# A change to a kernel

A Trainium2 kernel in raw Bass. Each change is traced through the code before it is run; then its result is given, and at the end why.

## The inputs

From the reference program:

~~~python
kernel_name = 'mk_prb_d1_jaxref_r4_85c1eb'
~~~

The reference program's inputs, by name, type and shape:

~~~text
L0_attn_x: float32 [4, 512, 512]
L0_attn_w_in: float32 [512, 2320]
L0_attn_conv_w: float32 [1280, 4]
L0_attn_conv_b: float32 [1280]
L0_attn_dt_bias: float32 [16]
L0_attn_A_log: float32 [16]
L0_attn_D: float32 [16]
L0_attn_norm_w: float32 [1024]
L0_attn_w_out: float32 [1024, 512]
L0_ffn_W1: float32 [2048, 512]
L0_ffn_W2: float32 [512, 2048]
L0_ffn_W3: float32 [2048, 512]
~~~

## The kernel

This version passes the check below. Parts that the changes do not touch are left out, as marked.

~~~python
import numpy as np
import concourse.bass as bass
from concourse import mybir
from contextlib import ExitStack
FP32, FP16, BF16, I32 = mybir.dt.float32, mybir.dt.float16, mybir.dt.bfloat16, mybir.dt.int32
ALU, ACT, AX = mybir.AluOpType, mybir.ActivationFunctionType, mybir.AxisListType
P = 128
NB, L, D = 4, 512, 512
KD = D // P
E, NH, HD, NS = 1024, 16, 64, 128
QE = E // P
CONV = E + 2 * NS
MC, MZ = CONV // P, E // P
TAPS = 4
NC = L // P
HF = 2048
JF = HF // P
# ... lines 18 to 20 left out
NT = MC + MZ + 2 * JF
PARTS, W2R = 5, 4
AHEAD = 3
FREE_BANK = 3
DT = 2 * E + 2 * NS
B_TILE, C_TILE = QE, QE + 1
CONV_ORDER = [B_TILE, C_TILE] + list(range(QE))
G0 = 4
# ... lines 29 to 49 stand in the diff
    "X": (3, 11, 18, 29),
    "S": (6, 12, 20, 27),
    "R": (8, 16, 24, 35),
    "E": (None, 6, 14, 22),
    "Y": (6, 14, 22, 32),
# ... lines 55 to 60 stand in the diff
def first_front():
    tokens = []
    for t in FIRST:
        head = t if t in ("G1S", "G1N") or not t[-1].isdigit() else t[:-1]
        i = 0 if head == t else int(t[-1])
        tokens.append(("C", B_TILE) if t == "B" else ("C", C_TILE) if t == "C" else (head, i))
    return tokens
def make_schedule(b):
    tiles = [(k, j) for j in range(JF) for k in "AU"] + [("G", j) for j in range(JF)]
# ... lines 70 to 74 left out
    else:
        for f in FRONT:
# ... lines 77 to 79 left out
            else:
                seq.append((f, (convs if f == "C" else gates).pop(0)))
            if seq[-1] == ("C", C_TILE):
                seq.append(("E", 0))
    steps = [(at if b else PREP_FIRST.get(kind, at), 0, (kind, b + 1)) for kind, at in PREP_AT.items() if b + 1 < NB]
# ... lines 85 to 90 left out
    for at, _, item in sorted(steps):
# ... lines 92 to 107 left out
    at = SCHEDULES[b].index(("T", 0))
# ... lines 109 to 135 left out
    for quad in range(4):
# ... lines 137 to 144 left out
        self.sem, self.per_batch, self.start = sem, per_batch, start
    def at(self, nb, i):
        assert nb * self.per_batch + self.start + i >= 0
        return nb * self.per_batch + (self.start + i + 1)
class Steps:
    def __init__(self, sem):
        self.sem, self.n = sem, 0
    def step(self, ins):
        ins.then_inc(self.sem, 1)
        self.n += 1
        return self.n
def build(nc, x, w_in, w_dt, w1, w3, w2, w_out, conv_w, conv_b, dt_bias, a_log, d_cols, norm_w, consts, out):
# ... lines 157 to 162 left out
    with ctx:
        def sb(name, shape, dt=FP32):
            return ctx.enter_context(nc.sbuf_tensor(name, shape, dt))
        def sem(name):
            return ctx.enter_context(nc.semaphore(name))
        con = sb("con", [P, 4 * P])
        ident, tri_le, tri_gt, ones = (con[:, i * P:(i + 1) * P] for i in range(4))
# ... lines 170 to 175 left out
        cw, cb = sb("cw", [P, MC, TAPS]), sb("cb", [P, MC])
# ... lines 177 to 180 left out
        row_sq = sb("row_sq", [P, 50])
        SQ_G0, SQ_G1, SQ_WO, SQ_Q, SQ_FREE, SQ_W2 = 0, 4, 9, 18, 34, 40
        nws = sb("nws", [P, QE])
        pool_mark, first = sb("pool_mark", [P, 1]), sb("first", [P, 1])
# ... lines 185 to 191 stand in the diff
            a = arena[:, used[0]:used[0] + words]
            used[0] += words
            return a if dt == FP32 else a.bitcast(dt)
        def cut(v, n):
            return v.rearrange("p (a b) -> p a b", a=n)
        def at(start, words):
            return arena[:, start:start + words]
        hid_at = used[0]
        hid_hi, hid_lo = cut(view(JF * L // 2, FP16), JF), cut(view(JF * L // 2, FP16), JF)
        XT = cut(view(MC * L), MC)
        gz = cut(view(MZ * L), MZ)
        csbc_at = used[0]
        csbc, Eb = cut(view(NH * P), NH), cut(view(NH * P), NH)
# ... lines 205 to 212 stand in the diff
        yl = cut(view(E // 2, FP16), QE)
        raw_at = used[0]
        raw = [cut(view(KD * P), KD) for _ in range(2)]
        parts = [view(KD * P, FP16) for _ in range(PARTS)]
        part_hi = [cut(v[:, 0:KD * P], KD) for v in parts]
        part_lo = [cut(v[:, KD * P:2 * KD * P], KD) for v in parts]
        tb = [view(L) for _ in range(2)]
        acc_at = used[0]
        acc = [view(L) for _ in range(2)]
        hs_at = used[0]
        hs = [view(L) for _ in range(2)]
        w2s_at = used[0]
        w2s = [cut(view(D, FP16), 2) for _ in range(W2R)]
        xraw_at = used[0]
        xraw = cut(view(NC * D), NC)
        racc_at = used[0]
        racc = cut(view(NC * D), NC)
        xr_at = used[0]
        xr = [view(D) for _ in range(2)]
# ... lines 232 to 239 left out
        TILE = KD * P
        CHUNK = 4 * TILE
# ... lines 242 to 246 left out
        sq_act = [at(a, CHUNK // 2).bitcast(BF16) for a in (xr_at, acc_at)]
# ... lines 248 to 259 left out
        def raw_load_view(quad, kind):
            if quad in (4, 7):
                return w2s_raw[:, kind]
            if quad == 6:
                return raw_pair if kind == 0 else hid_raw[:, :, 7]
            first = 5 if quad == 5 else 2 * quad
            return hid_raw[:, kind, first:first + 2]
        def front_raw(p):
            return raw[p] if p < 2 else staged[:, p - 2, :].rearrange("p (k m) -> p k m", k=KD)
        def raw_tile(p):
            if p < N_FRONT:
                return front_raw(p)
            quad, n = divmod(p - N_FRONT, 4)
            return raw_load_view(quad, n % 2)[:, n // 2].rearrange("p (k m) -> p k m", k=KD)
        ps = ctx.enter_context(nc.psum_tensor("ps", [P, 8 * L], FP32))
        def bank(i, n=1):
            return ps[:, i * L:(i + n) * L]
# ... lines 277 to 280 left out
        d_w2r = [sem(f"d_w2r{k}") for k in range(JF // 2)]
# ... lines 282 to 284 left out
        d_quad = [sem(f"d_quad{i}") for i in range(QUADS)]
# ... lines 286 to 290 left out
        sq_g0, sq_g1, sq_g1_pool, sq_g1_dve, sq_wo = (
            sem(n) for n in ("sq_g0", "sq_g1", "sq_g1_pool", "sq_g1_dve", "sq_wo"))
# ... lines 293 to 295 left out
        scale_g0, scale_g1, scale_13, scale_w2, scale_wo = (
            sem(n) for n in ("scale_g0", "scale_g1", "scale_13", "scale_w2", "scale_wo"))
        sq_quads, quad_sums, sq_w2_dve = sem("sq_quads"), sem("quad_sums"), sem("sq_w2_dve")
# ... lines 299 to 303 left out
        def signal(name, per_batch, start=0):
            signals.append(Signal(sem(name), per_batch, start))
            return signals[-1]
# ... lines 307 to 312 left out
        xt_done = signal("xt_done", MC, 1)
# ... lines 314 to 323 left out
        pe_tot = signal("pe_tot", NC)
# ... lines 325 to 343 left out
        sqr_ok = signal("sqr_ok", NC)
        mean_read = signal("mean_read", NC)
        yscl_ok = signal("yscl_ok", NC)
# ... lines 347 to 352 stand in the diff
        xh_ok = signal("xh_ok", NC)
        xl_ok = signal("xl_ok", NC)
        pe_dt = signal("pe_dt", 1)
# ... lines 356 to 359 left out
        dt_a = signal("dt_a", 1)
        pe_sums = signal("pe_sums", 1)
        pe_cst = signal("pe_cst", 1)
# ... lines 363 to 369 stand in the diff
        def weight_tile(key):
            kind, i = key
            return w1[i] if kind == "A" else w3[i]
# ... lines 373 to 376 left out
        def out_bank(c):
            return (bank(FREE_BANK), bank(FREE_BANK)) if c < NC - 1 else (bank(5), bank(5))
        block = ctx.enter_context(nc.Block())
        def quad_tile(quad, kind, n):
            return N_FRONT + 4 * quad + 2 * n + kind
        def load_raw(sp, quad, kind):
            if quad < 4:
                sp.wait_ge(w_lo.sem, w_lo.at(0, 8 * kind + 2 * quad + 3))
            elif quad == 5:
                sp.wait_ge(w_lo.sem, w_lo.at(0, quad_tile(3, kind, 0)))
            elif quad == 6:
                sp.wait_ge(w_lo.sem, w_lo.at(0, 1 if kind == 0 else quad_tile(3, 1, 1)))
            elif quad == 7:
                sp.wait_ge(w_lo.sem, w_lo.at(0, quad_tile(4, kind, 1)))
            src = (w1, w3)[kind]
            sp.dma_start(raw_load_view(quad, kind), src[2 * quad:2 * quad + 2].rearrange("n p c -> p n c")).then_inc(d_quad[quad], 16)
# ... lines 393 to 413 left out
        def _(sp):
# ... lines 415 to 419 left out
            for k, (lo, hi) in enumerate(G1_PIECES):
                sp.dma_start(staged[:, lo - 2:hi - 2, :], w_in[lo:hi].rearrange("n p c -> p n c")).then_inc(d_g1[k], 16)
# ... lines 422 to 426 left out
            for b in range(NB):
                for kind, i in SCHEDULES[b]:
# ... lines 429 to 444 left out
                    elif kind == "HL":
                        sp.wait_ge(esub_ok.sem, esub_ok.at(0, NC - 1))
                        for s in range(2):
                            sp.wait_ge(d_mid[s], 16 * (JF // 4))
# ... lines 449 to 464 left out
                    elif kind == "U" and i >= JF - W2R and b > 0:
                        if b == 1 and i == JF - W2R:
                            for s in range(W2R):
                                sp.wait_ge(d_w2st[s], 16 * (JF // W2R))
# ... lines 469 to 476 left out
        def three(out_ap, lhs, rhs, n):
            for i in range(n):
                for s, (a, c) in enumerate(((0, 0), (0, 1), (1, 0))):
                    ins = nc.tensor.matmul(out_ap, lhs(i, a), rhs(i, c), start=(i == 0 and s == 0),
# ... lines 481 to 484 left out
        def pe_transposes(pe, nb, quarters=range(NC)):
            for t in quarters:
# ... lines 487 to 494 left out
                for k in range(KD):
                    ins = nc.tensor.transpose(xt_bank(nb, t)[:, k * P:(k + 1) * P], xraw[:, t, k * P:(k + 1) * P], ident)
                ins.then_inc(pe_xt.sem, 1)
        def pe_dt_proj(pe, nb):
# ... lines 499 to 502 left out
            for t in range(NC):
                ins = three(bank(6)[:, t * NH:(t + 1) * NH], lambda k, a: xs[a][:, k, t * P:(t + 1) * P],
                            lambda k, c: ws[c][:, k, :], KD)
            ins.then_inc(pe_dt.sem, 1)
        def pe_cumsums(pe, nb):
# ... lines 508 to 510 left out
            nc.tensor.matmul(bank(7)[:, 2 * W4:3 * W4], ones, av, start=True, stop=True).then_inc(pe_sums.sem, 1)
            for t in range(NC):
                ins = nc.tensor.matmul(bank(6)[0:NH, t * P:(t + 1) * P], av[:, t * NH:(t + 1) * NH], tri_le,
                                       start=True, stop=True)
            ins.then_inc(pe_cst.sem, 1)
        def pe_norm(pe, lo, hi, done, start=True):
            nc.tensor.matmul(bank(FREE_BANK)[:, 0:hi - lo], ones, row_sq[:, lo:hi], start=start, stop=True).then_inc(done, 1)
        @block.tensor
        def _(pe):
# ... lines 520 to 532 left out
            for b in range(NB):
                def claim(key):
# ... lines 535 to 539 left out
                    elif bank_no >= 4 and b > 0:
                        pe.wait_ge(mamba_evac.sem, mamba_evac.at(b, -1))
                        if b == 1:
                            pe.wait_ge(evac.sem, evicted(0, ("H", JF - 1)))
                    return bank(bank_no)
                def project(key):
                    p = POS[b][key]
                    if b == 0 and p == 0:
                        to, terms = claim(key), ((part_hi[0], xh), (part_lo[0], xh), (part_hi[0], xl))
                        pe.wait_ge(xh_ok.sem, xh_ok.at(0, NC - 1))
                        pe.wait_ge(w_hi.sem, w_hi.at(0, 0))
                        for s, (w, v) in enumerate(terms):
# ... lines 552 to 555 left out
                            for k in range(KD):
                                ins = nc.tensor.matmul(to, w[:, k, :], v[:, k, :], start=(s == 0 and k == 0),
                                                       stop=(s == 2 and k == KD - 1))
                        ins.then_inc(tile_done.sem, 1)
# ... lines 560 to 564 left out
                    to = claim(key)
                    w = (part_hi[p % PARTS], part_lo[p % PARTS])
                    three(to, lambda k, a: w[a][:, k, :], lambda k, c: xs[c][:, k, :], KD).then_inc(tile_done.sem, 1)
                for kind, i in SCHEDULES[b]:
# ... lines 569 to 572 left out
                    elif kind == "G1N":
                        pe.wait_ge(scale_g0, 1)
                        pe.wait_ge(sq_g1, G1_ACT)
# ... lines 576 to 578 left out
                        for n in range(4):
                            nc.tensor.matmul(bank(FREE_BANK), ones16, sq_pool[0][:, n * TILE:(n + 1) * TILE], start=(n == 0),
                                             stop=False)
                        pe_norm(pe, SQ_G1, SQ_G1 + 4, norm_sums, start=False)
                    elif kind == "F":
# ... lines 584 to 589 left out
                        for n in range(2):
                            ins = nc.tensor.matmul(bank(6 + n), had_a, w2_raw[:, (2 * i + n) * D:(2 * i + n + 1) * D], start=True, stop=True)
                        ins.then_inc(f_done, 1)
                    elif kind == "QS":
                        if i == 0:
# ... lines 595 to 613 stand in the diff
                        if i == 0:
                            pe.wait_ge(scale_w2, 1)
                            pe.wait_ge(xdt_ok.sem, xdt_ok.at(0, NC - 1))
                        else:
                            pe.wait_ge(evac.sem, evicted(0, ("H", i - 1)))
# ... lines 619 to 625 stand in the diff
                        pe.wait_ge(xt_done.sem, xt_done.at(b, MC - 1))
                        if c == 0:
                            pe.wait_ge(evac.sem, evicted(b, last_in(b, 4, 5)))
# ... lines 629 to 635 left out
                        for q in range(QE):
                            ins = nc.tensor.transpose(bank(4, 2)[:, q * P:(q + 1) * P], XT[:, q, cols], ident)
                        ins.then_inc(pe_x.sem, 1)
# ... lines 639 to 641 left out
                    elif kind == "S":
                        pe.wait_ge(bs_ok.sem, bs_ok.at(b, c))
                        pe.wait_ge(gm_ok.sem, gm_ok.at(b, c))
                        if c > 0:
# ... lines 646 to 649 left out
                            for q in range(QE):
                                ins = nc.tensor.matmul(bank(6, 2)[:, q * P:(q + 1) * P], state[:, q * P:(q + 1) * P],
                                                       XT[:, C_TILE, cols], start=True, stop=True)
                            ins.then_inc(pe_off.sem, 1)
                        if c < NC - 1:
                            pe.wait_ge(xdec_ok.sem, xdec_ok.at(b, c))
                            for h in range(2):
                                ins = nc.tensor.matmul(bank(4 + h), Bs, Xdec[:, h * L:(h + 1) * L], start=True, stop=True)
                            ins.then_inc(pe_state.sem, 1)
                    elif kind == "Y":
# ... lines 660 to 662 left out
                        for h in range(NH):
                            r, q = HD * (h % 2), h // 2
                            ins = nc.tensor.matmul(bank(6, 2)[r:r + HD, q * P:(q + 1) * P], Xdt[:, h * HD:(h + 1) * HD],
                                                   Eb[:, h, :], start=True, stop=True)
                        ins.then_inc(pe_diag.sem, 1)
                    elif kind == "N":
                        pe.wait_ge(sq_ok.sem, sq_ok.at(b, c))
                        if c == 0:
                            pe.wait_ge(ffn_evac.sem, ffn_evac.at(b, FREE_BANK - NC))
                            if b == 0:
# ... lines 673 to 681 stand in the diff
                            pe.wait_ge(wo_l, QE)
                        pe.wait_ge(yl_ok.sem, yl_ok.at(b, c))
                        pe.wait_ge(mean_read.sem, mean_read.at(b, c))
                        ys = (yh, yl)
                        three(out_bank(c)[1], lambda q, a: ys[a][:, q, :], lambda q, d: wos[d][:, q, :], QE).then_inc(pe_wout.sem, 1)
                    elif kind == "G":
                        pe.wait_ge(hid_l.sem, hid_l.at(b, i))
                        if b == 0:
                            pe.wait_ge(evac.sem, evicted(0, ("H", i)))
                        else:
                            pe.wait_ge(d_w2s[i % W2R], ((b - 1) * (JF // W2R) + (i // W2R + 1)) * 16)
                        hw = (hid_hi, hid_lo)
                        for t in (0, FREE_BANK, 1, 2):
                            if i == 0 and t == FREE_BANK:
                                pe.wait_ge(mamba_evac.sem, mamba_evac.at(b, NC - 2))
                            elif i == 0:
                                pe.wait_ge(evac.sem, evicted(b, STREAMS[b][NT - 1]))
                            for s, (a, d) in enumerate(((0, 0), (0, 1), (1, 0))):
                                ins = nc.tensor.matmul(bank(t), hw[a][:, i, t * P:(t + 1) * P], w2s[i % W2R][:, d, :],
                                                       start=(i == 0 and s == 0), stop=(i == JF - 1 and s == 2),
                                                       skip_group_check=True)
                        ins.then_inc(w2_used.sem, 1)
                    elif kind == "XT":
                        pe.wait_ge(diag_read.sem, diag_read.at(b, NC - 1))
                        pe.wait_ge(mamba_evac.sem, mamba_evac.at(b, NC - 1))
# ... lines 707 to 743 left out
        def _(act):
# ... lines 745 to 754 left out
            def square(junk, w, column, done):
                nc.scalar.activation(junk, w, ACT.Square, accum_out=row_sq[:, column:column + 1]).then_inc(done, 1)
# ... lines 757 to 764 left out
            def split_hi(p):
                if p < N_FRONT:
                    act.wait_ge(scale_g0 if p < G0 else scale_g1, 1)
                else:
                    act.wait_ge(scale_13, SUMS_OF[(p - N_FRONT) // 4] + 1)
# ... lines 770 to 782 left out
            for k in range(1):
                act.wait_ge(d_g1[k], 16)
                act.wait_ge(sq_g0 if k == 0 else sq_g1, 3 if k == 0 else k)
                square(sq_act[0], staged[:, G1_PIECES[k][0] - 2:G1_PIECES[k][1] - 2, :].rearrange("p n c -> p (n c)"), SQ_G1 + k, sq_g1)
            for b in range(NB):
                def tanh_slot(key):
# ... lines 789 to 794 left out
                    if kind == "C":
                        act.wait_ge(xt_done.sem, xt_done.at(b, C_ORDER[i]))
# ... lines 797 to 799 left out
                def finish(key):
# ... lines 801 to 803 left out
                    if kind == "C":
                        n = C_ORDER[i]
                        act.wait_ge(tile_done.sem, tile_done.at(b, p))
                        act.wait_ge(xt_done.sem, xt_done.at(b, max(n - 2, -1)))
# ... lines 808 to 820 left out
                    if p > 0 and STREAMS[b][p - 1][0] == "C":
# ... lines 822 to 825 left out
                for kind, i in SCHEDULES[b]:
# ... lines 827 to 832 left out
                    elif kind == "G1S":
                        act.wait_ge(d_g1[1], 16)
                        act.wait_ge(sq_g1, 1)
# ... lines 836 to 855 stand in the diff
                        act.wait_ge(f_done, i + 1)
                        nc.scalar.activation(w2m[i % 2], bank(6, 2), ACT.Copy).then_inc(f_out_ok, 1)
                        if i % 2 == 0:
# ... lines 859 to 861 left out
                    elif kind == "H":
# ... lines 863 to 870 left out
                    elif kind == "WOQ":
# ... lines 872 to 874 left out
                        nc.scalar.activation(wo_junk, wo_raw[:, i, :], ACT.Square, scale=nw[:, i:i + 1],
                                             accum_out=row_sq[:, SQ_WO + i:SQ_WO + i + 1]).then_inc(sq_wo, 1)
                    elif kind == "WOH":
                        act.wait_ge(scale_wo, 1)
                        nc.scalar.activation(wo_hi[:, i, :], wo_raw[:, i, :], ACT.Copy, scale=nws[:, i:i + 1]).then_inc(wo_h, 1)
                    elif kind == "E":
                        if b == 0 and c == 0:
                            act.wait_ge(f_done, JF // 2)
                            act.wait_ge(sq_w2_dve, JF // 4)
                        elif b == 1 and c == 0:
                            act.wait_ge(h_done, JF)
# ... lines 886 to 889 left out
                        if c > 0:
                            act.wait_ge(t1_ok.sem, t1_ok.at(b, c - 2))
                            for r in range(2):
                                act.dma_start(ecsb[HD * r:HD * r + HD, :].rearrange("p (q l) -> p q l", q=QE),
# ... lines 894 to 900 stand in the diff
                        nc.scalar.activation(Bs, bank(6)[:, 0:P], ACT.Copy).then_inc(bs_ok.sem, 1)
                    elif kind == "X":
                        act.wait_ge(emin_ok.sem, emin_ok.at(b, c))
                        nc.scalar.activation(Eb, Eb, ACT.Exp).then_inc(eexp_ok.sem, 1)
                    elif kind == "S":
# ... lines 906 to 908 left out
                    elif kind == "Y":
                        if b == 0 and c == 0:
                            act.wait_ge(d_mid[0], 16 * (JF // 4))
                        act.wait_ge(ygate_ok.sem, ygate_ok.at(b, c))
                        nc.scalar.activation(t1, y, ACT.Square, accum_out=ssum).then_inc(sq_ok.sem, 1)
                    elif kind == "N":
                        act.wait_ge(yscl_ok.sem, yscl_ok.at(b, c))
                        act.wait_ge(pe_wout.sem, pe_wout.at(b, c - 1))
                        nc.scalar.activation(yh, y.rearrange("p (q l) -> p q l", q=QE), ACT.Copy, scale=yscl).then_inc(yh_ok.sem, 1)
# ... lines 918 to 926 left out
        def rsqrt(dve, steps, v, r, tmp, vh):
            k = steps.step(nc.vector.tensor_scalar(tmp.bitcast(I32), v.bitcast(I32), 1, None, ALU.logical_shift_right))
            steps.step(nc.vector.tensor_scalar(vh, v, -0.5, None, ALU.mult))
            dve.wait_ge(steps.sem, k)
            k = steps.step(nc.vector.tensor_scalar(r.bitcast(I32), tmp.bitcast(I32), -1, 0x5F3759DF, ALU.mult, ALU.add))
            for _ in range(3):
                dve.wait_ge(steps.sem, k)
                k = steps.step(nc.vector.tensor_tensor(tmp, r, r, ALU.mult))
                dve.wait_ge(steps.sem, k)
                k = steps.step(nc.vector.tensor_tensor(tmp, tmp, vh, ALU.mult))
                dve.wait_ge(steps.sem, k)
                k = steps.step(nc.vector.scalar_tensor_tensor(out=r, in0=tmp, scalar=1.5, in1=r, op0=ALU.add, op1=ALU.mult))
            dve.wait_ge(steps.sem, k)
# ... lines 940 to 964 left out
        def dve_dt(dve, steps, nb):
            dve.wait_ge(pe_dt.sem, pe_dt.at(nb, 0))
            nc.vector.scalar_tensor_tensor(out=heads(dr), in0=heads(bank(6)[:, 0:W4]), scalar=f_in[:, 0:1],
                                           in1=dtb[:].unsqueeze(1).to_broadcast([P, NC, NH]), op0=ALU.mult,
                                           op1=ALU.add).then_inc(dt_raw.sem, 1)
            dve.wait_ge(dt_exp.sem, dt_exp.at(nb, 0))
            nc.vector.tensor_scalar(du, de, 1.0, None, ALU.add).then_inc(dt_u.sem, 1)
# ... lines 972 to 984 left out
        def _(dve):
            steps = Steps(dve_steps)
            nc.vector.memset(row_sq[:], 2.0 ** -60).then_inc(guards, 1)
# ... lines 988 to 1001 left out
            for t in range(NC - 1):
                nc.vector.tensor_scalar(xraw[:, t, :], xraw[:, t, :], rstd[:, t:t + 1], nmr[:, t:t + 1], ALU.mult,
                                        ALU.add).then_inc(xn_dve, 1)
# ... lines 1005 to 1031 left out
            nc.vector.tensor_copy(ones16, ones).then_inc(ones16_ok, 1)
# ... lines 1033 to 1035 left out
            lo, hi = G1_PIECES[G1_DVE]
            w = staged[:, lo - 2:hi - 2, :].rearrange("p n c -> p (n c)")
            nc.vector.scalar_tensor_tensor(out=sq_pool[1][:, 0:(hi - lo) * TILE], in0=w, scalar=1.0, in1=w, op0=ALU.mult, op1=ALU.mult,
                                           accum_out=row_sq[:, SQ_G1 + 2:SQ_G1 + 3]).then_inc(sq_g1_dve, 1)
            for b in range(NB):
                def silu_conv(key):
                    n = TANH[b][key]
                    dve.wait_ge(tanh_ok.sem, tanh_ok.at(b, n))
                    nc.vector.scalar_tensor_tensor(out=XT[:, key[1], :], in0=tb[n % 2], scalar=1.0,
                                                   in1=acc[C_ORDER[key[1]] % 2], op0=ALU.add,
                                                   op1=ALU.mult).then_inc(xt_done.sem, 1)
                def finish(key):
# ... lines 1048 to 1051 left out
                    if kind == "C":
# ... lines 1053 to 1059 left out
                        for s in range(1, TAPS):
                            ins = nc.vector.scalar_tensor_tensor(out=a[:, s:L], in0=src[:, 0:L - s],
# ... lines 1062 to 1068 left out
                        ins.then_inc(evac.sem, 1)
                    elif kind == "Z":
                        dve.wait_ge(tanh_ok.sem, tanh_ok.at(b, tanh[key]))
                        nc.vector.scalar_tensor_tensor(out=gz[:, i, :], in0=tb[tanh[key] % 2], scalar=1.0, in1=src,
                                                       op0=ALU.add, op1=ALU.mult).then_inc(evac.sem, 1)
                    elif kind == "A":
                        dve.wait_ge(tanh_ok.sem, tanh_ok.at(b, tanh[key]))
                        dve.wait_ge(hid_l.sem, hid_l.at(b, max(i - 2, -1)))
                        nc.vector.scalar_tensor_tensor(out=hs[i % 2], in0=tb[tanh[key] % 2], scalar=1.0, in1=src,
                                                       op0=ALU.add, op1=ALU.mult).then_inc(evac.sem, 1)
# ... lines 1079 to 1085 left out
                for kind, i in SCHEDULES[b]:
                    c = i
                    if kind in WEIGHTS:
# ... lines 1089 to 1093 left out
                        if kind != "C" and p > 1 and STREAMS[b][p - 2][0] == "C":
                            silu_conv(STREAMS[b][p - 2])
                    elif kind == "G1S":
                        dve.wait_ge(norm_sums, 2)
                        to_scale(IN1, bank(FREE_BANK), ALU.add)
# ... lines 1099 to 1103 left out
                    elif kind == "F":
                        if i % 2 == 1:
                            dve.wait_ge(d_w2r[i], 16)
                            if i == 1:
                                dve.wait_ge(norm_sums, 2)
                            nc.vector.scalar_tensor_tensor(out=w2_junk, in0=w2_pair[i], scalar=1.0, in1=w2_pair[i], op0=ALU.mult,
                                                           op1=ALU.mult, accum_out=row_sq[:, SQ_W2 + i:SQ_W2 + i + 1]).then_inc(sq_w2_dve, 1)
# ... lines 1111 to 1120 stand in the diff
                                                ALU.mult).then_inc(scale_13, 1)
                    elif kind == "W2S":
                        quads = slice(W13, W13 + QUADS)
                        steps.step(nc.vector.tensor_reduce(out=top[:, 0:1], in_=scl[:, quads], axis=AX.X, op=ALU.min))
                        k = steps.step(nc.vector.tensor_reduce(out=top[:, 1:2], in_=inv[:, quads], axis=AX.X, op=ALU.max))
# ... lines 1126 to 1134 left out
                    elif kind == "H":
# ... lines 1136 to 1138 left out
                    elif kind == "WOS":
# ... lines 1140 to 1147 left out
                    elif kind == "T":
                        if b == 0 and c == 0:
                            dve.wait_ge(sq_w2, JF // 4)
# ... lines 1151 to 1166 left out
                    elif kind == "R":
                        if 0 < c < NC - 1:
                            dve.wait_ge(pe_state.sem, pe_state.at(b, c))
                            dve.wait_ge(sdec_ok.sem, sdec_ok.at(b, c - 1))
                            nc.vector.tensor_tensor(state, bank(4, 2), state, ALU.add).then_inc(state_ok.sem, 1)
                    elif kind == "Y":
# ... lines 1173 to 1177 left out
                        nc.vector.tensor_tensor(y, bank(6, 2), XD, ALU.add).then_inc(diag_read.sem, 1)
# ... lines 1179 to 1182 left out
                    elif kind == "Q":
                        dve.wait_ge(sq_ok.sem, sq_ok.at(b, c))
                        nc.vector.tensor_reduce(out=sqr, in_=t1.rearrange("p (q l) -> p l q", q=QE), axis=AX.X,
                                                op=ALU.add).then_inc(sqr_ok.sem, 1)
                    elif kind == "N":
                        dve.wait_ge(pe_tot.sem, pe_tot.at(b, c))
                        k = steps.step(nc.vector.tensor_copy(ytot, out_bank(c)[0][:, 0:1]))
                        dve.wait_ge(steps.sem, k)
                        k = steps.step(nc.vector.tensor_scalar(yhalf.bitcast(I32), ytot.bitcast(I32), 1, 0x3F800000,
                                                               ALU.logical_shift_right, ALU.bitwise_and))
                        dve.wait_ge(steps.sem, k)
                        nc.vector.tensor_scalar(yscl.bitcast(I32), yhalf.bitcast(I32), -1, 204 << 23, ALU.mult,
                                                ALU.add).then_inc(yscl_ok.sem, 1)
                        steps.step(nc.vector.tensor_scalar(yinv.bitcast(I32), yhalf.bitcast(I32), 1, 50 << 23, ALU.mult, ALU.add))
                    elif kind == "V":
                        y3 = y.rearrange("p (q l) -> p q l", q=QE)
                        dve.wait_ge(yh_ok.sem, yh_ok.at(b, c))
                        nc.vector.scalar_tensor_tensor(out=yl, in0=y3, scalar=yscl, in1=yh, op0=ALU.mult,
                                                       op1=ALU.subtract).then_inc(yl_ok.sem, 1)
# ... lines 1202 to 1213 stand in the diff
                            dve.wait_ge(d_out, b * (NC * 16) + 1)
                        nc.vector.scalar_tensor_tensor(out=racc[:, c, :], in0=out_bank(c)[1], scalar=row[:, 0:1], in1=xr[c % 2],
                                                       op0=ALU.mult, op1=ALU.add).then_inc(mamba_evac.sem, 1)
# ... lines 1217 to 1221 left out
                    elif kind == "DT":
                        dve_dt(dve, steps, i)
                    elif kind == "OUT":
                        dve.wait_ge(w2_used.sem, w2_used.at(b, JF - 1))
                        dve.wait_ge(mamba_evac.sem, mamba_evac.at(b, NC - 1))
                        for t in range(NC):
                            nc.vector.scalar_tensor_tensor(out=racc[:, t, :], in0=bank(t), scalar=f_w2[:, 0:1],
# ... lines 1229 to 1234 stand in the diff
                                    ALU.add).then_inc(xn_pool, 1)
            pool.wait_ge(d_g1[G1_POOL], 16)
            for n, tile in enumerate(range(*G1_PIECES[G1_POOL])):
                w = staged[:, tile - 2, :]
                nc.gpsimd.tensor_tensor(sq_pool[0][:, n * TILE:(n + 1) * TILE], w, w, ALU.mult).then_inc(sq_g1_pool, 1)
            for b in range(NB):
                for kind, i in SCHEDULES[b]:
# ... lines 1242 to 1245 left out
                    elif kind == "E":
                        pool.wait_ge(d_csbc, (b * NC + (c + 1)) * 16)
                        if b == 0 and c == 0:
                            pool.wait_ge(f_done, JF // 2)
                            pool.wait_ge(sq_w2, JF // 4)
                            pool.wait_ge(sq_w2_dve, JF // 4)
# ... lines 1252 to 1256 left out
                        nc.gpsimd.tensor_tensor(pool_mark[:], ones[:, 0:1], ones[:, 0:1], ALU.mult)
                        nc.gpsimd.tensor_scalar(Eb, Eb, 0.0, -3.0e38, ALU.min, ALU.max).then_inc(emin_ok.sem, 1)
                    elif kind == "T":
                        pool.wait_ge(xt_done.sem, xt_done.at(b, MC - 1))
                        if b == 0 and c == 0:
                            pool.wait_ge(d_mid[1], 16 * (JF // 4))
                        pool.wait_ge(diag_read.sem, diag_read.at(b, c - 1))
                        nc.gpsimd.tensor_tensor(XD.rearrange("p (q l) -> p q l", q=QE), XT[:, 0:QE, c * P:(c + 1) * P],
                                                dcol[:].unsqueeze(2).to_broadcast([P, QE, P]), ALU.mult).then_inc(xd_ok.sem, 1)
                        if c < NC - 1:
                            pool.wait_ge(xdt_ok.sem, xdt_ok.at(b, c))
# ... lines 1268 to 1273 stand in the diff
                        nc.gpsimd.tensor_tensor(XD, XD, t1, ALU.add).then_inc(t2_ok.sem, 1)
                        if c < NC - 1:
                            nc.gpsimd.tensor_tensor(state.rearrange("p (h d) -> p h d", h=NH), state.rearrange("p (h d) -> p h d", h=NH),
                                                    tot[:, c * NH:(c + 1) * NH].unsqueeze(2).to_broadcast([P, NH, HD]),
                                                    ALU.mult).then_inc(sdec_ok.sem, 1)
def constants():
# ... lines 1280 to 1282 left out
    return np.concatenate([np.eye(P), k[:, None] <= k[None, :], k[:, None] > k[None, :],
                           np.ones((P, P)), signs, sixteen], axis=1).astype(np.float32)
def kernel(L0_attn_x, L0_attn_w_in, L0_attn_conv_w, L0_attn_conv_b, L0_attn_dt_bias, L0_attn_A_log, L0_attn_D,
# ... lines 1286 to 1292 left out
    in_columns = [E + i * P if kind == "C" else i * P for kind, i in STREAMS[0][:N_FRONT]]
# ... lines 1294 to 1319 left out
~~~

## The check

Each version is built for the chip and then run in the instruction-level simulator with its race detector on. The run must end, and the outputs must be finite and agree with the reference within bounds. A version can fail by a data race, a semaphore race, a deadlock, NaN or inf, wrong values, a read of memory that it has not written, or a refusal by the build. The simulator fills memory that was never written with NaN and refuses most reads of bytes that still belong to an earlier tile. The race detector takes semaphore waits and drains, with what follows from them, as order. Queue order serves between TensorE's matmuls and transposes, except in the row-tile case below; on another engine it does not order a compute instruction's write after an earlier compute instruction's read, whatever the distance. It also counts as data races, when nothing orders them, two engines on one PSUM bank and 32-partition quadrant, reads included; two matmuls from different row tiles of one tiling mode into one bank and quadrant; and two Pool instructions in which different Q7 cores both read or both write the same 16 partitions, the cores being counted from each operand's start partition. A wait on an engine's compute instruction covers its earlier compute instructions. Most reads of SBUF or PSUM bytes last written under another tensor's name are refused, padding included.

## Change 1, to the kernel above

~~~diff
--- before.py
+++ after.py
@@ -29,21 +29,23 @@
 N_FRONT = MC + MZ
 G1_PIECES = ((4, 8), (8, 12), (12, 16), (16, 18))
 QUADS = 2 * JF // 4
-QUAD_SUMS = ((0,), (1,), (2, 3, 4), (5, 6), (7,))
-QUAD_SQUARES = ((0,), (1,), (2, 3, 4), (5,), (6,), (7,))
+QUAD_SUMS = ((0,), (1,), (2,), (3, 4), (5,), (6,), (7,))
+QUADS_EARLY = 4
 SUMS_OF = {q: n for n, quads in enumerate(QUAD_SUMS) for q in quads}
 G1_ACT, G1_POOL, G1_DVE = 2, 2, 3
 WARM = (32, 8)
-FIRST = ("B G1S C C0 G1N C1 Z0 DT C2 Z1 C3 Z2 SUM F0 C4 F1 Z3 F2 C5 F3 Z4 SQ0 F4 C6 F5 WOL Z5 QS0 F6 C7 SQ1 F7 Z6 E0 Z7 QS1 SQ2 A0").split()
+FIRST = ("B G1S C C0 G1N C1 Z0 DT C2 Z1 C3 Z2 SUM C4 Z3 F0 C5 F1 Z4 SQ0 F2 C6 F3 Z5 F4 QS0 C7 F5 SQ1 Z6 F6 Z7 F7 QS1 E0 A0").split()
 SPLITS = {0: ()}
 FRONT = "CZCCZCZCZCZCPCZCZCPZ"
-FIRST_AT = ([("WOQ", q, q // 2 + 1) for q in range(8)] + [("WOS", 0, 6)] +
-            [("WOH", q, at) for q, at in enumerate((7, 7, 8, 8, 9, 10, 11, 12))] +
-            [("QS", 2, 2), ("SQ", 3, 13), ("SQ", 4, 15), ("QS", 3, 16), ("SQ", 5, 19), ("QS", 4, 23)] +
-            [("XL", 0, 15), ("HL", 0, 28), ("W2S", 0, 26)] +
-            [("H", j, 30 + j) for j in range(JF)])
-STEP_FIRST = {"T": (3, 11, 19, 28), "X": (4, 14, 22, 31), "S": (6, 14, 22, 32), "R": (8, 17, 25, 35), "E": (None, 8, 16, 24),
-              "Y": (8, 16, 24, 34), "N": (10, 18, 26, 36), "Q": (10, 18, 26, 36), "V": (12, 20, 28, 38), "W": (14, 22, 30, 40)}
+FIRST_AT = ([("WOL", 0, 1)] + [("WOQ", q, q // 2 + 4) for q in range(8)] + [("WOS", 0, 9)] +
+            [("WOH", q, at) for q, at in enumerate((10, 10, 11, 11, 12, 13, 14, 15))] +
+            [("SQ", 2, 1), ("QS", 2, 3), ("SQ", 3, 4), ("SQ", 4, 5), ("QS", 3, 7), ("SQ", 5, 12), ("QS", 4, 13), ("SQ", 6, 15),
+             ("QS", 5, 18), ("SQ", 7, 19), ("QS", 6, 20)] +
+            [("XL", 0, 17), ("HL", 0, 28), ("W2S", 0, 25)] +
+            [("H", j, at) for j, at in enumerate((30, 31, 32, 33, 34, 35, 35, 38, 39, 40, 41, 42, 43, 44, 45, 46))])
+STEP_FIRST = {"T": (4, 12, 20, 29), "X": (6, 15, 23, 32), "S": (7, 15, 23, 33), "R": (9, 18, 26, 35), "E": (None, 10, 18, 26),
+              "Y": (9, 17, 25, 34), "N": (12, 19, 27, 36), "Q": (12, 19, 27, 36), "V": (14, 21, 29, 38), "W": (16, 23, 30, 40),
+              "ROW": (15, 22, 30, 39)}
 PREP_FIRST = {"LN": 35, "XT": 42, "DT": 43, "SUM": 48}
 STEP_AT = {
     "T": (3, 7, 17, 26),
@@ -55,6 +57,7 @@
     "N": (8, 16, 24, 34),
     "Q": (8, 16, 24, 34),
     "V": (10, 18, 26, 36),
+    "ROW": (11, 19, 27, 37),
     "W": (12, 20, 28, 38),
 }
 PREP_AT = {"LN": 35, "XT": 40, "DT": 41, "SUM": 48}
@@ -185,7 +188,7 @@
         f_in, f_half0, f_half, f_out, f_w2 = (sb(n, [P, 1]) for n in ("f_in", "f_half0", "f_half", "f_out", "f_w2"))
         f_13, f_had = sb("f_13", [P, QUADS]), sb("f_had", [P, QUADS])
         top = sb("top", [P, 2])
-        arena_words = 45669
+        arena_words = 45670
         arena = sb("arena", [P, arena_words])
         used = [0]
         def view(words, dt=FP32):
@@ -205,8 +208,8 @@
         Xdt_at = used[0]
         Xdt, Xdec, ecsb, state, t1, XD, y = (view(E) for _ in range(7))
         Bs, Gm = view(P), view(P)
-        sqr, small = view(P), view(8)
-        ssum, ytot, yhalf, yscl, yinv, nv, nr, ntmp = (small[:, i:i + 1] for i in range(8))
+        sqr, small = view(P), view(9)
+        ssum, ytot, yhalf, yscl, yinv, nv, nr, ntmp, nmh = (small[:, i:i + 1] for i in range(9))
         row = view(1)
         yh = cut(view(E // 2, FP16), QE)
         yl_at = used[0]
@@ -347,6 +350,8 @@
         yh_ok = signal("yh_ok", NC)
         yl_ok = signal("yl_ok", NC)
         mamba_evac = signal("mamba_evac", NC, 1)
+        guess_ok = signal("guess_ok", NC)
+        root_ok = signal("root_ok", NC)
         ln_ok = signal("ln_ok", 1)
         xn_ok = signal("xn_ok", NC)
         pe_xt = signal("pe_xt", NC)
@@ -363,7 +368,7 @@
         sums_ok = signal("sums_ok", 1)
         cst_ok = signal("cst_ok", 1)
         ecst_ok = signal("ecst_ok", 1)
-        dve_steps, act_steps = sem("dve_steps"), sem("act_steps")
+        dve_steps, act_steps, pool_steps = sem("dve_steps"), sem("act_steps"), sem("pool_steps")
         N_PAR = 6
         def evicted(b, key):
             return evac.at(0, EVICTION[b, key])
@@ -595,19 +600,19 @@
                             pe.wait_ge(scale_g1, 1)
                         else:
                             pe.wait_ge(scale_13, i)
-                        if i == 2:
+                        if i == 3:
                             pe.wait_ge(sq_w2, JF // 4)
                             pe.wait_ge(sq_w2_dve, JF // 4)
-                        elif i == 3:
+                        elif i in (4, 6):
+                            pe.wait_ge(yscl_ok.sem, yscl_ok.at(0, (i - 4) // 2))
+                        elif i == 5:
                             pe.wait_ge(mamba_evac.sem, mamba_evac.at(0, 0))
-                        elif i == 4:
-                            pe.wait_ge(mamba_evac.sem, mamba_evac.at(0, 1))
                         pe.wait_ge(sq_quads, 2 * (QUAD_SUMS[i][-1] + 1))
                         lo, n = QUAD_SUMS[i][0], len(QUAD_SUMS[i])
                         to = bank(FREE_BANK)
-                        nc.tensor.matmul(to[:, 0:2 * n], ones, row_sq[:, SQ_Q + 2 * lo:SQ_Q + 2 * (lo + n)], start=True, stop=False)
-                        ins = nc.tensor.matmul(to[:, 0:2 * n], ones, row_sq[:, SQ_FREE:SQ_FREE + 2 * n], start=False, stop=True)
-                        if i == 2:
+                        nc.tensor.matmul(to[:, 2:2 + 2 * n], ones, row_sq[:, SQ_Q + 2 * lo:SQ_Q + 2 * (lo + n)], start=True, stop=False)
+                        ins = nc.tensor.matmul(to[:, 2:2 + 2 * n], ones, row_sq[:, SQ_FREE:SQ_FREE + 2 * n], start=False, stop=True)
+                        if i == 3:
                             ins = nc.tensor.matmul(to[:, 8:17], ones, row_sq[:, SQ_W2:SQ_W2 + 9], start=True, stop=True)
                         ins.then_inc(quad_sums, 1)
                     elif kind == "H":
@@ -619,7 +624,7 @@
                         pe.wait_ge(d_h[i % W2R], 16 * (i // W2R + 1))
                         nc.tensor.matmul(bank(4), had_b, h_raw[i % W2R], start=True, stop=True).then_inc(h_done, 1)
                     elif kind == "WOS":
-                        pe.wait_ge(scale_13, 3)
+                        pe.wait_ge(scale_13, 4)
                         pe.wait_ge(sq_wo, QE)
                         pe_norm(pe, SQ_WO, SQ_WO + 9, norm_sums)
                     elif kind == "T":
@@ -673,9 +678,13 @@
                                 pe.wait_ge(scale_wo, 1)
                         else:
                             pe.wait_ge(mamba_evac.sem, mamba_evac.at(b, c - 1))
+                            if b == 0 and c == 1:
+                                pe.wait_ge(scale_13, 6)
                         nc.tensor.matmul(out_bank(c)[0][:, 0:1], ones, ssum, start=True, stop=True).then_inc(pe_tot.sem, 1)
                     elif kind == "V":
                         pe.wait_ge(sqr_ok.sem, sqr_ok.at(b, c))
+                        if b == 0 and c < 2:
+                            pe.wait_ge(scale_13, 5 + 2 * c)
                         nc.tensor.matmul(out_bank(c)[0][:, 1:2], sqr, cmean[:], start=True, stop=True).then_inc(pe_mean.sem, 1)
                     elif kind == "W":
                         if b == 0 and c == 0:
@@ -836,20 +845,19 @@
                         lo, hi = G1_PIECES[1]
                         square(sq_act[0], staged[:, lo - 2:hi - 2, :].rearrange("p n c -> p (n c)"), SQ_G1 + 1, sq_g1)
                     elif kind == "SQ":
-                        for quad in QUAD_SQUARES[i]:
-                            act.wait_ge(d_quad[quad], 32)
-                            if quad == 0:
-                                act.wait_ge(sq_g1, G1_ACT)
-                            elif quad == 5:
-                                act.wait_ge(xt_done.sem, xt_done.at(0, MC - 1))
-                            junk = sq_act[quad >= 5]
-                            for half_of in range(2):
-                                if quad not in (0, 5):
-                                    act.wait_ge(sq_quads, 2 * quad + half_of - 1)
-                                column = SQ_Q + 2 * quad + half_of
-                                nc.scalar.activation(junk[:, half_of * 2 * TILE:(half_of + 1) * 2 * TILE].rearrange("p (s c) -> p s c", s=2),
-                                                     raw_load_view(quad, half_of), ACT.Square,
-                                                     accum_out=row_sq[:, column:column + 1]).then_inc(sq_quads, 1)
+                        act.wait_ge(d_quad[i], 32)
+                        if i == 0:
+                            act.wait_ge(sq_g1, G1_ACT)
+                        elif i == QUADS_EARLY:
+                            act.wait_ge(xt_done.sem, xt_done.at(0, MC - 1))
+                        junk = sq_act[i >= QUADS_EARLY]
+                        for half_of in range(2):
+                            if i not in (0, QUADS_EARLY):
+                                act.wait_ge(sq_quads, 2 * i + half_of - 1)
+                            column = SQ_Q + 2 * i + half_of
+                            nc.scalar.activation(junk[:, half_of * 2 * TILE:(half_of + 1) * 2 * TILE].rearrange("p (s c) -> p s c", s=2),
+                                                 raw_load_view(i, half_of), ACT.Square,
+                                                 accum_out=row_sq[:, column:column + 1]).then_inc(sq_quads, 1)
                     elif kind == "F":
                         if i >= 2:
                             act.wait_ge(d_mid[i % 2], 16 * (i // 2))
@@ -894,7 +902,7 @@
                                               ecs_rows[b, c].rearrange("(q r) l -> r q l", r=2)[r].partition_broadcast(HD)).then_inc(d_ecsb, 16)
                     elif kind == "T":
                         if b == 0 and c == 0:
-                            act.wait_ge(sq_quads, 10)
+                            act.wait_ge(sq_quads, 2 * QUADS_EARLY)
                         act.wait_ge(mamba_evac.sem, mamba_evac.at(b, max(c - 2, -1)))
                         act.dma_start(xr[c % 2], x[b, c * P:(c + 1) * P, :]).then_inc(d_xr[c % 2], 16)
                         act.wait_ge(pe_b.sem, pe_b.at(b, c))
@@ -1111,10 +1119,10 @@
                     elif kind == "QS":
                         dve.wait_ge(quad_sums, i + 1)
                         lo, n = W13 + QUAD_SUMS[i][0], len(QUAD_SUMS[i])
-                        if i == 2:
+                        if i == 3:
                             to_scale(W2, bank(FREE_BANK)[:, 8:17], ALU.add)
                         k = steps.step(nc.vector.tensor_reduce(out=total[:, lo:lo + n], axis=AX.X, op=ALU.max,
-                                                               in_=bank(FREE_BANK)[:, 0:2 * n].rearrange("p (q k) -> p q k", k=2)))
+                                                               in_=bank(FREE_BANK)[:, 2:2 + 2 * n].rearrange("p (q k) -> p q k", k=2)))
                         dve.wait_ge(steps.sem, k)
                         scale_of(lo, n, total[:, lo:lo + n])
                         nc.vector.tensor_scalar(f_13[:, lo - W13:lo - W13 + n], inv[:, lo:lo + n], 0.5 / XS, None,
@@ -1202,12 +1210,17 @@
                         dve.wait_ge(pe_mean.sem, pe_mean.at(b, c))
                         nc.vector.tensor_scalar(nv, out_bank(c)[0][:, 1:2], EPS, None, ALU.add).then_inc(mean_read.sem, 1)
                         dve.wait_ge(mean_read.sem, mean_read.at(b, c))
-                        rsqrt(dve, steps, nv, nr, ntmp, yhalf)
-                        k = steps.step(nc.vector.tensor_scalar(row, nr, yinv, f_out[:, 0:1], ALU.mult, ALU.mult))
+                        k = steps.step(nc.vector.tensor_scalar(ntmp.bitcast(I32), nv.bitcast(I32), 1, None, ALU.logical_shift_right))
+                        steps.step(nc.vector.tensor_scalar(nmh, nv, -0.5, None, ALU.mult))
+                        dve.wait_ge(steps.sem, k)
+                        nc.vector.tensor_scalar(nr.bitcast(I32), ntmp.bitcast(I32), -1, 0x5F3759DF, ALU.mult,
+                                                ALU.add).then_inc(guess_ok.sem, 1)
                     elif kind == "W":
                         dve.wait_ge(d_xr[c % 2], (b * (NC // 2) + (c // 2 + 1)) * 16)
                         k = steps.step(nc.vector.tensor_scalar(xr[c % 2], xr[c % 2], rp1_cur[:, c:c + 1], nmr_cur[:, c:c + 1],
                                                                ALU.mult, ALU.add))
+                        dve.wait_ge(root_ok.sem, root_ok.at(b, c))
+                        k = steps.step(nc.vector.tensor_scalar(row, nr, yinv, f_out[:, 0:1], ALU.mult, ALU.mult))
                         dve.wait_ge(steps.sem, k)
                         dve.wait_ge(pe_wout.sem, pe_wout.at(b, c))
                         if c == 0:
@@ -1229,6 +1242,7 @@
                                                            in1=racc[:, t, :], op0=ALU.mult, op1=ALU.add).then_inc(ffn_evac.sem, 1)
         @block.gpsimd
         def _(pool):
+            newton = Steps(pool_steps)
             nc.gpsimd.memset(XT[:, MC - 1, 0:L // 2], 0.0).then_inc(warm_ok, 1)
             pool.wait_ge(ln_ok.sem, ln_ok.at(0, 0))
             nc.gpsimd.tensor_scalar(xraw[:, NC - 1, :], xraw[:, NC - 1, :], rstd[:, NC - 1:NC], nmr[:, NC - 1:NC], ALU.mult,
@@ -1268,6 +1282,20 @@
                             nc.gpsimd.tensor_tensor(Xdec.rearrange("p (h d) -> p h d", h=NH), Xdt.rearrange("p (h d) -> p h d", h=NH),
                                                     dec[:, c * NH:(c + 1) * NH].unsqueeze(2).to_broadcast([P, NH, HD]),
                                                     ALU.mult).then_inc(xdec_ok.sem, 1)
+                    elif kind == "ROW":
+                        pool.wait_ge(guess_ok.sem, guess_ok.at(b, c))
+                        for n in range(3):
+                            k = newton.step(nc.gpsimd.tensor_tensor(ntmp, nr, nr, ALU.mult))
+                            pool.wait_ge(newton.sem, k)
+                            k = newton.step(nc.gpsimd.tensor_tensor(ntmp, ntmp, nmh, ALU.mult))
+                            pool.wait_ge(newton.sem, k)
+                            k = newton.step(nc.gpsimd.tensor_scalar(ntmp, ntmp, 1.5, None, ALU.add))
+                            pool.wait_ge(newton.sem, k)
+                            ins = nc.gpsimd.tensor_tensor(nr, ntmp, nr, ALU.mult)
+                            if n < 2:
+                                k = newton.step(ins)
+                                pool.wait_ge(newton.sem, k)
+                        ins.then_inc(root_ok.sem, 1)
                     elif kind == "S" and c > 0:
                         pool.wait_ge(t1_ok.sem, t1_ok.at(b, c - 1))
                         pool.wait_ge(xd_ok.sem, xd_ok.at(b, c))
~~~

### Trace

1. Hunks in order.
 - QUAD_SUMS grows from 5 groups to 7. QUAD_SQUARES goes and QUADS_EARLY=4 arrives. FIRST, FIRST_AT and STEP_FIRST move steps, and "ROW" is added.
 - STEP_AT gains "ROW".
 - The arena grows by one word. `small` grows from 8 to 9 columns, with `nmh` new.
 - Signals `guess_ok` and `root_ok` and semaphore `pool_steps` are added.
 - PE QS uses new columns 2.. of bank 3 and new waits. WOS waits for scale_13 of 4. N and V get scale_13 waits.
 - ACT SQ handles one quad per step, and T waits for sq_quads of 8.
 - DVE QS reads columns 2... The Newton loop leaves DVE, and `row` moves into W.
 - Pool gets the `newton` counter and a ROW step.

2. Does FIRST change the weight stream? Both strings give B C C0 C1 Z0 C2 Z1 C3 Z2 C4 Z3 C5 Z4 C6 Z5 C7 Z6 Z7 A0. Only F, SQ, QS and WOL moved, so `in_columns` and TANH order are unaffected. F0 to F7 all still precede E0, which satisfies `pool.wait_ge(f_done, JF // 2)`.

3. Coverage of SQ and QS. SQ0 and SQ1 are in the front, and SQ2 to SQ7 sit at 1, 4, 5, 12, 15, 19. QS0 and QS1 are in the front, and QS2 to QS6 at 3, 7, 13, 18, 20. PE waits on sq_quads for 2, 4, 6, 10, 12, 14, 16. Each is preceded by its SQ: QS3 at 7 needs quad 4 (at 5), QS4 needs quad 5 (12), QS5 needs quad 6 (15), and QS6 needs quad 7 (19).

4. Do the splits outrun the sums? Tiles of quad q start at p=18+4q. Quad 5 starts at offset 20 with its sum at 13. Quad 6 starts at 24 with its sum at 18. Quad 7 starts at 28 with its sum at 20. With AHEAD=3 each scale arrives first. Quads 3 and 4 share group 3 at 7, against offset 12.

5. Can an SQ wait for a load that needs later ACT work? Quad 5's load waits on w_lo for p=30 and 31, offsets 12 and 13, split about three tiles earlier; SQ5 is at 12. Quad 6, kind 1, needs p=33 (offset 15), and SQ6 is at 15. Quad 7 needs p=37 (offset 19), and SQ7 is at 19. With that lead each split comes before the square. The SP placement of these loads is left out.

6. Junk buffers. CHUNK//2 is 1024 words, which is exactly `acc` (2*512) or `xr` (2*512). Quad 4 now writes acc, guarded by `act.wait_ge(xt_done.sem, xt_done.at(0, MC - 1))`: DVE's last read of acc is done. For i=5, half 0, the wait is 9, which is the completion of quad 4's half 0. For i=3, half 1, the wait is 6, quad 2's half 1. The rotation is right.

7. T(0) on ACT waits for `2 * QUADS_EARLY` = 8, the last user of xr being quad 3. SQ3 and T(0) both have position 4. If T came first on ACT, its own queue would block SQ3 for ever. The sort is `sorted(steps)` on (at, rank, item); with equal ranks "SQ" sorts before "T". The printed PREP steps use rank 0, but the ranks of FIRST_AT and STEP_FIRST are in lines left out. This stays a risk; no printed line shows a fault.

8. Bank 3 through b=0.
 - WOS waits for scale_13 of 4, so QS3's columns 2:6 and 8:17 have been read: f_13's increment follows those reads on DVE.
 - N(0) at 12 waits for scale_wo and writes column 0.
 - QS4 at 13 waits on `yscl_ok.at(0, 0)`, which follows the ytot copy out of column 0, and writes 2:4.
 - V(0) at 14 waits for scale_13 of 5, and DVE's QS4 read is over.
 - W(0) waits on mean_read.
 - QS5 at 18 waits on mamba_evac of chunk 0.
 - N(1) at 19 waits for scale_13 of 6.
 - QS6 at 20 waits on yscl_ok of chunk 1.
 - V(1) at 21 waits for 7.
 Every PE write and DVE read alternates under a semaphore. No accumulation group is open across these, so clearing the has_written bits, which the Trainium skill's page "PSUM — Partial Sum Buffer" says covers the whole bank in a quadrant, costs nothing.

9. Do these waits cycle? DVE meets N0 (12), QS4 (13), V0 (14), W0 (16), QS5 (18), N1 (19), QS6 (20), V1 (21), and PE has the same order. ACT's last SQ before each is at 12, 15, 19. N(0) needs ACT Y (9), and SQ5 is behind that. No cycle appears.

10. Columns: SQ_FREE+2n is at most 38, below SQ_W2=40. The W2 group reads 40:49 of 50. Column 8 of bank 3 starts past 2+4=6. The rearrange of `[2:2+2n]` gives n pairs.

11. ROW inputs. DVE shifts nv into ntmp (waited), writes nmh without a wait, then writes nr with guess_ok. Pool waits on guess_ok, and a wait on an engine's compute instruction covers its earlier compute instructions, so nmh is covered. No PSUM operand reaches Pool, and the ops are mult and add on fp32 SBUF. Different Q7 cores would touch the same partitions only if start partitions differed; all are [P,1] from partition 0.

12. The Pool loop: n=0 issues four newton steps, each waited. n=1 does the same. n=2 has three waited, and the last write of nr raises root_ok. newton advances 11 per chunk, and Pool is its only incrementer. The arithmetic (ntmp+1.5)*nr matches the old fused form.

13. Chunk c+1's writes against Pool's reads. DVE's V(c+1) rewrites ntmp, nmh and nr. W(c) lies before it (16<21, 23<29, 30<38) and holds `dve.wait_ge(root_ok.sem, root_ok.at(b, c))`. nr's read by `row` is closed by `dve.wait_ge(steps.sem, k)`. nv's readers are covered through guess_ok and root_ok. yinv, written in N(c+1), follows the waited row read; N(1)=19 is after W(0)=16.

14. `row` in W: could its write race the previous racc read? PE's N(c+1) waited on mamba_evac of c before pe_mean, which DVE awaited in V. For c=0 of a later batch, ffn_evac follows OUT's mamba_evac wait. Closed. yinv's own write precedes the shift step that V waits on, so its read in W is ordered.

15. Pool order. ROW(2) and W(2) are both at 30 but on different engines, so a tie does no harm. Before ROW(2), Pool needs T(3) (29), whose waits are on diag_read(2) (Y 25) and xd inputs. In STEP_AT, ROW(2) and S(3) tie at 27; S(3) needs DVE work before W(2) at 28. ROW(3)=37 sits between V 36 and W 38. No deadlock there.

16. H: sixteen positions, the last 46. G(j) follows at about 32+j, so H7 at 38 precedes G7 at 39 and H15 at 46 precedes G15 at 47. H0 at 30 waits on xdt_ok(3) from T(3) at 29.

17. Space: 182676 to 182680 bytes stays inside the same 32-byte unit. The word from view(9) matches the arena's growth. Moved WOL/WOQ regions and `wo_junk` are left out.

18. Weighing: the printed lines show no fault. The riskiest new access is Pool's in-place work on ntmp and nr, closed by guess_ok and by root_ok in W. The leading doubt is the position-4 tie on ACT, then hidden overlays moved by WOL and WOQ. The forecast is a pass, with deadlock as the likeliest alternative.

Verdict before the run: it passes the check (chance of passing: 75 in 100).

### Result

The version passed the check. It also gave the right result on a Trainium2 chip.

## Why change 1 passed

A near version failed with a data race:

~~~text
PsumBankConflict: PSUM bank conflict (core 0): DVE READ(ps) and the earlier PE WRITE(ps) both use PSUM bank 3, partitions 0-31, and nothing orders them: the earlier instruction is PE instruction #682 and engine DVE is only synchronized with PE instructions through #669.
Prior Instruction I-1574 :  PE Matmult wait:S[mamba_evac]>=2 out=[dt.float32@ps_set+1536:[[4096, 128], [1, 1]]] in=[dt.float32@arena_set+29056:[[45670, 128], [1, 1]], dt.float32@con_set+384:[[512, 128], [1, 128]]] start_tensor_calc=True stop_tensor_calc=True tile_size=(128, 128) tile_position=(0, 0)  update:S[pe_tot]++1
[cut]
~~~

From that version to this one:

~~~diff
--- before.py
+++ after.py
@@ -679,4 +679,6 @@
                         else:
                             pe.wait_ge(mamba_evac.sem, mamba_evac.at(b, c - 1))
+                            if b == 0 and c == 1:
+                                pe.wait_ge(scale_13, 6)
                         nc.tensor.matmul(out_bank(c)[0][:, 0:1], ones, ssum, start=True, stop=True).then_inc(pe_tot.sem, 1)
                     elif kind == "V":
~~~

Bank 3 could break most easily. In batch 0 the quad sums, the norm total, the mean and the W product take turns in it. The quad sums, the norm total and the mean use columns that do not overlap, while the W product fills the whole bank. The message's rule, which the skill's PSUM page also gives for the chip, counts bank and 32-partition quadrant, so separate columns give no protection.

QS 5 is placed at 18 and N 1 at 19. PE's QS 5 waits for `mamba_evac.at(0, 0)`, which is 2. N 1 waits for the same value through `mamba_evac.at(b, c - 1)`. That wait says nothing about DVE's `tensor_reduce` of `bank(FREE_BANK)[:, 2:2 + 2 * n]` for QS 5. The near version's N 1 had no wait for that reduce. Its message names a PE matmul with `wait:S[mamba_evac]>=2` that updates `pe_tot`, which is N 1. The DVE reader is not named and is likely the QS 5 reduce.

Here `pe.wait_ge(scale_13, 6)` closes the gap. DVE raises `scale_13` once per group, after the reduce has been awaited, so 6 means that groups 0 to 5 have been read. The neighbouring turns have their own waits: `yscl_ok` for QS 4 and QS 6, `5 + 2 * c` (5 and 7) for V 0 and V 1, and `mamba_evac` for QS 5.

The trace in hindsight. The forecast was right. Step 8 decided it: it walks bank 3 turn by turn and has "N(1) at 19 waits for scale_13 of 6", the line the near version lacked. Step 18 ranked Pool's `nr` and `ntmp` as the riskiest access, while the near run broke at bank 3.

Step 2 is false in "Only F, SQ, QS and WOL moved": E0 moved too, from before Z7 to after QS1. F7 still precedes it.

Steps 4 and 5 rested on left-out placement, step 7 on unseen sort ranks, step 15 on unseen S waits, and step 17 on unseen overlays. The pass settles the position 4 tie on ACT and the simulator's view of the moved WOL and WOQ work.

To carry over. When small results of several steps share one PSUM bank and a schedule is changed, list every PE write and DVE read of that bank in the new order, and find for each write the wait that covers the last read, whatever the columns.
